# Move the four G-operand differences from the Pool engine to the Vector engine, with a new order of the Vector body

A Trainium2 kernel in raw Bass, reviewed for correctness before it was run.

## The reference

~~~python
import numpy as np
import jax
import jax.numpy as jnp
def _softmax(x, axis=-1):
    return jax.nn.softmax(x, axis=axis)
def _gelu(x):
    return jax.nn.gelu(x, approximate=True)
def _silu(x):
    return jax.nn.silu(x)
def _sigmoid(x):
    return jax.nn.sigmoid(x)
def _layernorm(x, axis=-1, eps=1e-05):
    m = jnp.mean(x, axis=axis, keepdims=True)
    v = jnp.var(x, axis=axis, keepdims=True)
    return (x - m) / jnp.sqrt(v + eps)
def _scatter_add(tgt, idx, src, axis=0):
    return tgt.at[idx].add(src)
def _segment_sum(src, seg, n):
    return jax.ops.segment_sum(src, seg, n)
kernel_name = 'mk_prb_d1_jaxref_r4_f3f054'
def setup_inputs(seed: int=0):
    np.random.seed(seed)
    _w = jnp.asarray
    def _L0_attn_setup():
        import jax, jax.numpy as jnp
        import numpy as np
        LN_EPS = 1e-05
        def _phi(x):
            return jax.nn.elu(x) + 1.0
        key = jax.random.key(seed)
        ks = jax.random.split(key, 5)
        B, N, D = (4, 2048, 256)
        s = 1.0 / np.sqrt(D)
        return {'H': jax.random.normal(ks[0], (B, N, D), dtype=jnp.float32), 'W_qkv': jax.random.normal(ks[1], (3 * D, D), dtype=jnp.float32) * s, 'b_qkv': jax.random.normal(ks[2], (3 * D,), dtype=jnp.float32) * 0.01, 'W_proj': jax.random.normal(ks[3], (D, D), dtype=jnp.float32) * s, 'b_proj': jax.random.normal(ks[4], (D,), dtype=jnp.float32) * 0.01, 'gamma': jnp.ones((D,), dtype=jnp.float32), 'beta': jnp.zeros((D,), dtype=jnp.float32)}
    _L0_attn_in = _L0_attn_setup()
    def _L0_ffn_setup():
        import jax, jax.numpy as jnp
        import numpy as np
        D_IN, D_HID = (256, 1024)
        def _ternary(key, shape):
            return jax.random.randint(key, shape, -1, 2).astype(jnp.float32)
        def _tlin(x, w, s):
            return jnp.einsum('bsi,oi->bso', x, w) * s
        key = jax.random.key(seed)
        ks = jax.random.split(key, 12)
        inv = lambda fan: 1.0 / np.sqrt(fan).astype(np.float32)
        return {'x': jax.random.normal(ks[0], (4, 512, D_IN), dtype=jnp.float32), 'w1_w': _ternary(ks[1], (D_HID, D_IN)), 'w1_s': jax.random.uniform(ks[2], (D_HID,), dtype=jnp.float32) * inv(D_IN), 'w2_w': _ternary(ks[3], (D_HID, D_IN)), 'w2_s': jax.random.uniform(ks[4], (D_HID,), dtype=jnp.float32) * inv(D_IN), 'h1_w': _ternary(ks[5], (D_HID, D_HID)), 'h1_s': jax.random.uniform(ks[6], (D_HID,), dtype=jnp.float32) * inv(D_HID), 'h2_w': _ternary(ks[7], (D_HID, D_HID)), 'h2_s': jax.random.uniform(ks[8], (D_HID,), dtype=jnp.float32) * inv(D_HID), 'w3_w': _ternary(ks[9], (D_IN, D_HID)), 'w3_s': jax.random.uniform(ks[10], (D_IN,), dtype=jnp.float32) * inv(D_HID)}
    _L0_ffn_in = _L0_ffn_setup()
    _d = {'L0_attn_H': _L0_attn_in['H'], 'L0_attn_W_qkv': _L0_attn_in['W_qkv'], 'L0_attn_b_qkv': _L0_attn_in['b_qkv'], 'L0_attn_W_proj': _L0_attn_in['W_proj'], 'L0_attn_b_proj': _L0_attn_in['b_proj'], 'L0_attn_gamma': _L0_attn_in['gamma'], 'L0_attn_beta': _L0_attn_in['beta'], 'L0_ffn_w1_w': _L0_ffn_in['w1_w'], 'L0_ffn_w1_s': _L0_ffn_in['w1_s'], 'L0_ffn_w2_w': _L0_ffn_in['w2_w'], 'L0_ffn_w2_s': _L0_ffn_in['w2_s'], 'L0_ffn_h1_w': _L0_ffn_in['h1_w'], 'L0_ffn_h1_s': _L0_ffn_in['h1_s'], 'L0_ffn_h2_w': _L0_ffn_in['h2_w'], 'L0_ffn_h2_s': _L0_ffn_in['h2_s'], 'L0_ffn_w3_w': _L0_ffn_in['w3_w'], 'L0_ffn_w3_s': _L0_ffn_in['w3_s']}
    _x0 = _d['L0_attn_H']
    _d['L0_attn_H'] = jax.random.normal(jax.random.fold_in(jax.random.key(seed), 1), (16, 512, 256), dtype=_x0.dtype)
    del _x0
    return _d
def reference(L0_attn_H, L0_attn_W_qkv, L0_attn_b_qkv, L0_attn_W_proj, L0_attn_b_proj, L0_attn_gamma, L0_attn_beta, L0_ffn_w1_w, L0_ffn_w1_s, L0_ffn_w2_w, L0_ffn_w2_s, L0_ffn_h1_w, L0_ffn_h1_s, L0_ffn_h2_w, L0_ffn_h2_s, L0_ffn_w3_w, L0_ffn_w3_s):
    def _L0_attn_ref(H, W_qkv, b_qkv, W_proj, b_proj, gamma, beta):
        import jax, jax.numpy as jnp
        import numpy as np
        LN_EPS = 1e-05
        def _phi(x):
            return jax.nn.elu(x) + 1.0
        B, N, D = H.shape
        num_heads = 16
        head_dim = D // num_heads
        residual = H
        qkv = jnp.einsum('bnd,ed->bne', H, W_qkv) + b_qkv
        qkv = qkv.reshape(B, N, 3, num_heads, head_dim).transpose(2, 0, 3, 1, 4)
        q, k, v = (qkv[0], qkv[1], qkv[2])
        q = _phi(q)
        k = _phi(k)
        kv = jnp.einsum('bhnd,bhnv->bhdv', k, v)
        k1 = k.sum(axis=2)
        qkv_out = jnp.einsum('bhnd,bhdv->bhnv', q, kv)
        qk1 = jnp.sum(q * k1[:, :, None, :], axis=-1, keepdims=True)
        out = qkv_out / jnp.clip(qk1, 1e-06, None)
        out = out.reshape(B, N, D)
        out = jnp.einsum('bnd,ed->bne', out, W_proj) + b_proj
        mu = out.mean(axis=-1, keepdims=True)
        var = out.var(axis=-1, keepdims=True)
        out = (out - mu) * jax.lax.rsqrt(var + LN_EPS) * gamma + beta
        return out + residual
    def _L0_ffn_ref(x, w1_w, w1_s, w2_w, w2_s, h1_w, h1_s, h2_w, h2_s, w3_w, w3_s):
        import jax, jax.numpy as jnp
        import numpy as np
        D_IN, D_HID = (256, 1024)
        def _ternary(key, shape):
            return jax.random.randint(key, shape, -1, 2).astype(jnp.float32)
        def _tlin(x, w, s):
            return jnp.einsum('bsi,oi->bso', x, w) * s
        h = jax.nn.silu(_tlin(x, w1_w, w1_s)) * _tlin(x, w2_w, w2_s)
        h = jax.nn.gelu(_tlin(h, h1_w, h1_s), approximate=False)
        h = jax.nn.gelu(_tlin(h, h2_w, h2_s), approximate=False)
        return _tlin(h, w3_w, w3_s)
    x = L0_attn_H
    xn = _layernorm(x, axis=-1)
    x = x + _L0_attn_ref(xn, L0_attn_W_qkv, L0_attn_b_qkv, L0_attn_W_proj, L0_attn_b_proj, L0_attn_gamma, L0_attn_beta) + _L0_ffn_ref(xn, L0_ffn_w1_w, L0_ffn_w1_s, L0_ffn_w2_w, L0_ffn_w2_s, L0_ffn_h1_w, L0_ffn_h1_s, L0_ffn_h2_w, L0_ffn_h2_s, L0_ffn_w3_w, L0_ffn_w3_s)
    return x
_drawn_inputs = setup_inputs
def setup_inputs(seed=0):
    import zlib
    import numpy as np
    out = dict(_drawn_inputs(seed))
    spreads = {'L0_attn_gamma': (1.0, 0.2), 'L0_attn_beta': (0.0, 0.1)}
    factors = {}
    for name, (base, spread) in spreads.items():
        noise = np.random.default_rng([zlib.crc32(name.encode()), seed]).standard_normal(out[name].shape)
        drawn = base * np.exp(spread * noise) if base else spread * noise
        out[name] = jnp.asarray(drawn.astype(out[name].dtype))
    for name, factor in factors.items():
        out[name] = (out[name] * factor).astype(out[name].dtype)
    return out
~~~

## The kernel before

This version passed the check below.

Parts that the change does not touch are left out, as marked.

~~~python
import concourse.bass as bass
from concourse import mybir
F32 = mybir.dt.float32
F32R = mybir.dt.float32r
U32 = mybir.dt.uint32
I32 = mybir.dt.int32
F16 = mybir.dt.float16
BF16 = mybir.dt.bfloat16
ALU = mybir.AluOpType
ACT = mybir.ActivationFunctionType
AX_X = mybir.AxisListType.X
P = 128
B, N, D = 16, 512, 256
HID = 1024
HEADS = 16
TC = N // P
DC = D // P
HC = HID // P
EPS = 1e-5
LIFT = 4096.0
F_HID = 2 * DC * HID
F_OUT = F_HID + 2 * HC * HID
W_GATE = 0
W_UP = W_GATE + DC * HID
W_OUT = W_UP + DC * HID
HK = HC // 2
HT = N // 2
BLOCK_COLS = HK * 2 * P
SETS = 4
A11, A12, A21, A22 = range(4)
PRODUCTS = 7
X_OF = {1: "B11", 2: "B21", 3: "B22", 4: "T4", 5: "T1", 6: "T2", 7: "T3"}
RAW_OF = {1: A11, 2: A12, 4: A22}
ORDER = (1, 5, 6, 7, 2, 3, 4)
PAIRED = tuple((s, i) for p in range(2) for i in ORDER for s in (2 * p, 2 * p + 1))
RING_PARTS = ((0, 1), (1, 2), (3, 2), (5, 2))
SUM_FOR = (5, 7, 6, 3)
READ_BY_SUM = {A22: 1, A21: 2, A11: 3, A12: 4}
SUM_READ_BY = {0: 3, 2: 4}
PLAIN = ((A11, "B11", "C11"), (A11, "B12", "C12"), (A21, "B11", "C21"), (A21, "B12", "C22"),
         (A12, "B21", "C11"), (A12, "B22", "C12"), (A22, "B21", "C21"), (A22, "B22", "C22"))
PLAIN_BLOCKS = (A11, A21, A12, A22)
PLAIN_BANK = ({"C11": 4, "C12": 5, "C21": 0, "C22": 1}, {"C11": 2, "C12": 3, "C21": 4, "C22": 5},
              {"C11": 0, "C12": 1, "C21": 2, "C22": 3}, {"C11": 4, "C12": 5, "C21": 1, "C22": 2})
PLAIN_PLACE = ({A11: 0, A21: 1, A12: 2, A22: 3}, {A11: 4, A21: 5, A12: 6, A22: 0},
               {A11: 1, A21: 2, A12: 3, A22: 4}, {A11: 5, A21: 6, A12: 1, A22: 2})
PLAIN_READ = ({}, {A22: (0, 1)}, {A11: (0, 3), A21: (0, 5), A12: (0, 7), A22: (1, 1)},
              {A11: (1, 3), A21: (1, 5), A12: (2, 1), A22: (2, 3)})
PLAIN_FREE = ((1, 7), (3, 7), (2, 7), (3, 3))
PLAIN_G = {"B11": 0, "B12": 2, "B21": 3, "B22": 4}
PLAIN_H = {"B11": 1, "B12": 5, "B21": 6, "B22": 0}
PLAIN_HI = ("G0B11", "G0B12", "G0B2", "G1B11", "G1B12", "G1B2", "H0B11", "H0B12", "H0B21", "H0B22", "H1B11", "H1B12",
            "H1B21", "H1B22", "O0C11", "O0C12", "O0C21", "O0C22", "O1C11", "O1C12", "O1C21", "O1C22")
PLAIN_LO = ("G0B11", "G0B12", "G1B11", "G1B12", "G0B21", "G1B21", "G0B22", "G1B22", "H0B11", "H0B12", "H0B21",
            "H0B22", "H1B11", "H1B12", "H1B21", "H1B22", "O0C11", "O0C12", "O0C21", "O0C22", "O1C11", "O1C12",
            "O1C21", "O1C22")
PLAIN_GELU = ("0C11", "0C12", "0C21", "0C22", "1C11", "1C12", "1C21", "1C22", "2C11", "2C12", "2C21", "2C22",
              "3C11", "3C12", "3C21", "3C22")
BANKS = ((4, 2, 0), (5, 3, 1)) * 2
ADDS = tuple(f"{2 * p + s}{c}" for p in range(2) for c in ("u", "w", "C22", "C12", "C21") for s in range(2))
GELUS = ("0C22", "0C11", "1C11", "1C22", "0C12", "1C12", "0C21", "1C21",
         "2C22", "3C22", "2C11", "3C11", "2C12", "3C12", "2C21", "3C21")
OUT_BANKS = (4, 0)
SLOTS = 7
A_SLOT = {"B11": 0, "T1": 1, "T3": 2, "B21": 3, "B22": 4, "T2": 5, "T4": 6}
H_SLOT = {"B11": 0, "T2": 1, "T3": 2, "B22": 3, "B21": 4, "T1": 5, "T4": 6}
VALUE_AT = {"B11": "T1", "B12": "T3", "T1": "T2", "T2": "T4", "T3": "T3", "T4": "T4", "B21": "B21", "B22": "B22"}
BLOCK_OF = {"C11": "B11", "C12": "B12", "C21": "B21", "C22": "B22"}
O_SLOT = {"C11": 0, "C12": 1, "C21": 2, "C22": 3}
V_GATE, V_UP, V_HID1, V_HID2, V_BQ = 0, HC, 2 * HC, 3 * HC, 4 * HC
V_COLS = 4 * HC + DC
R_OUT, R_GAMMA, R_BETA, R_BPROJ, R_BKV = 0, D, 2 * D, 3 * D, 4 * D
R_COLS = 6 * D
WARM_UP = 5
TURNS = B - 2
ALL_BLOCKS = SETS * (PRODUCTS + 1) * BLOCK_COLS
BLOCKS_PER_TURN, GATE_PER_TURN, OUT_PER_TURN = ALL_BLOCKS // TURNS, F_HID // TURNS, HC * D // TURNS
CHECKS = 6
CHECK_COLS = -(-(BLOCKS_PER_TURN + GATE_PER_TURN + OUT_PER_TURN) // CHECKS)
LAST_BLOCKS = BLOCKS_PER_TURN - (CHECKS - 1) * CHECK_COLS
assert 0 < LAST_BLOCKS and LAST_BLOCKS + GATE_PER_TURN + OUT_PER_TURN <= CHECK_COLS
REST = ((ALL_BLOCKS - TURNS * BLOCKS_PER_TURN, TURNS * BLOCKS_PER_TURN),
# ... lines 83 to 85 left out
GATE_ORDER = (0, 4, 1, 5, 2, 6, 3, 7)
GATE_PAIRS = 3
LO_FIRST_GROUPS = (1, 3, 6)
HI_FIRST, LO_FIRST = (0, 1), (1, 0)
(A_T0, A_T1,
 A_Q0, A_Q1,
 A_C0, A_C1, A_C2, A_C3,
 A_KV0, A_KV1,
 A_S0, A_S1, A_S2, A_S3,
 A_R0, A_R1,
 A_P0, A_P1) = range(18)
A_STEPS = A_P1 + 1
HH = HEADS // DC
VW = P + 2
KW = P + HH
HI = ("G0B11", "G0T1", "G0B2", "G0T2", "G0T4", "G1B11", "G0T3", "G1T1", "G1T2", "G1B2", "G1T3", "G1T4",
      "H0B22", "H0B11", "H1B11", "H1B22", "H0T1", "H1T1", "H0T2", "H1T2", "H0T3", "H1T3", "H0B21", "H1B21", "H0T4", "H1T4",
      "O0C22", "O1C22", "O0C11", "O1C11", "O0C12", "O1C12", "O0C21", "O1C21")
LO = ("G0B11", "G0T1", "G0T2", "G1B11", "G1T1", "G0T3", "G1T2", "G1T3", "G0B21", "G1B21", "G0B22", "G1B22", "G0T4", "G1T4",
      "H0B11", "H1B11", "H0T1", "H1T1", "H0T2", "H1T2", "H0B22", "H1B22", "H0T3", "H1T3", "H0T4", "H1T4", "H0B21", "H1B21",
      "O0C22", "O1C22", "O0C11", "O1C11", "O0C12", "O1C12", "O0C21", "O1C21")
POOL_T = ("G0T1", "G0T2", "G0T4", "G0T3", "G1T1", "G1T2", "G1T3", "G1T4")
DVE_T = ("H0T1", "H1T1", "H0T2", "H1T2", "H0T3", "H1T3", "H0T4", "H1T4")
class Count:
    def __init__(self, sem, per, credit=0, unit=1):
        self.sem, self.per, self.credit, self.unit = sem, per, credit, unit
    def at(self, t, n):
        return t * (self.per * self.unit) + (self.credit + n + 1) * self.unit
class Named(Count):
    def __init__(self, sem, names, first=1):
        super().__init__(sem, len(names), -first * len(names))
        self.names = names
    def after(self, t, name):
        return self.sem, self.at(t, self.names.index(name))
def block_kernel(nc, H, w_ffn, w_attn, vecs, rows, consts, out):
    x_dram = H.rearrange("b (c p) d -> b p c d", c=TC)
    qkv_dram = w_attn[:, 0:DC * 3 * D].rearrange("p (k o) -> p k o", k=DC)
    out_halves = out.rearrange("b (h c p) d -> (b h) p c d", h=2, p=P)
    blocks_dram = nc.dram_tensor("weight_blocks", (P, SETS * (PRODUCTS + 1) * BLOCK_COLS), F32, kind="Internal").ap()
# ... lines 125 to 204 left out
    ps = nc.alloc_psum_tensor("ps", [P, 8, N], F32)
# ... lines 206 to 236 left out
    def high_halves(weights):
        return weights.bitcast(BF16)[:, 1::2]
    def value(group, block):
        buf, slot = values(group)
        return buf[:, :, slot[VALUE_AT[block]], 1, :]
    def sem(name):
        return nc.alloc_semaphore(name)
# ... lines 244 to 293 left out
    att_ready = Count(sem("attention_step_ready"), A_STEPS)
    plain_prod = Named(sem("plain_product_ready"), tuple(f"{s}{n}" for s in range(4) for n in range(len(PLAIN))), 0)
    plain_gelu = Named(sem("plain_gelu_made"), PLAIN_GELU, 0)
    plain_hi = Named(sem("plain_hi_made"), PLAIN_HI, 0)
    plain_lo = Named(sem("plain_lo_made"), PLAIN_LO, 0)
    prod = Named(sem("product_ready"), tuple(f"{s}P{i}" for s, i in PAIRED))
    silu_made = Count(sem("silu_made"), HC)
    first_kept = Count(sem("first_product_kept"), 4, -4)
    gelu = Named(sem("gelu_made"), GELUS)
    hi = Named(sem("hi_made"), HI)
    xnT_hi = Count(sem("xnT_hi_made"), DC)
    q_read = Count(sem("q_exp_relu_made"), DC)
    ot_hi = Count(sem("attention_by_row_hi"), 2)
    k_act = Count(sem("k_exp_relu_made"), TC)
    h_made = Count(sem("gated_value_made"), HC, HC)
    add = Named(sem("products_added"), ADDS)
    lo_half = Named(sem("lo_made"), LO)
    dve_t = Named(sem("difference_made_by_dve"), DVE_T)
    pool_t = Named(sem("difference_made_by_pool"), POOL_T)
    xnT_split = Count(sem("xnT_split"), DC)
    xnT_cut = Count(sem("xnT_lo_cut_to_16_bits"), 1)
    out_read = Count(sem("output_group_read"), 2, 2)
    out_made = Count(sem("output_half_made"), 2)
    last_ready = Count(sem("last_output_first_chunk_ready"), 1)
    last_read = Count(sem("last_output_first_chunk_read"), 1)
    last_made = Count(sem("last_output_first_chunk_made"), 1)
    last_stored = Count(sem("last_output_first_chunk_stored"), 1, unit=16)
    z_made = Count(sem("z_made"), TC)
    q_made = Count(sem("q_made"), DC)
    k_made = Count(sem("k_made"), TC)
    ones_put = Count(sem("ones_beside_v"), 1)
    kv_cut = Count(sem("kv_cut_to_heads"), 2 * DC)
    den_clipped = Count(sem("denominator_clipped"), TC)
    den_inverted = Count(sem("denominators_inverted"), 2)
# ... lines 328 to 362 left out
                                    (2, "C21"): "1C11", (2, "C22"): "1C12", (3, "C11"): "1C21", (3, "C12"): "1C22",
                                    (3, "C21"): "2C12", (3, "C22"): "2C21"}[s, c])
    def plain_operand(group, block):
        buf, full, short, pair = {"G0": (ha, ha_values, ha_short, 0), "G1": (ha, ha_values, ha_short, 1),
                                  "H0": (hb, hb_values, hb_short, 0), "H1": (ha, ha_values, ha_short, 0)}[group]
        slot = (PLAIN_G if group[0] == "G" else PLAIN_H)[block]
        two = slice(2 * pair, 2 * pair + 2)
        value_slot = A_SLOT["T1"] if group[0] == "G" and block == "B11" else slot
        return buf[:, two, slot, 0, :], short[:, two, slot, 1, 0:HT], full[:, two, value_slot, 1, :]
    def hi_made(t, group, block):
        name = "B2" if group[0] == "G" and block in ("B21", "B22") else block
        return hi.after(t, group + name)
    def lo_made(t, group, block):
        return lo_half.after(t, group + block)
    def difference_made(t, group, block):
        name = group + block
        return dve_t.after(t, name) if name in DVE_T else pool_t.after(t, name)
    def value_made(t, group, block):
        which = int(group[1])
        if group[0] == "G":
            o = 2 * which + 1 + (HK if block in ("B21", "B22") else 0)
            return h_made.sem, h_made.at(t, GATE_ORDER.index(o))
        return gelu.after(t, f"{which}C{block[1:]}")
    def lo_place_free(t, group, block):
        return {"T1": lo_made(t, group, "B11"), "T2": lo_made(t, group, "T1"),
                "B21": difference_made(t, group, "T4"), "B22": difference_made(t, group, "T3")}[block]
    def halves(tmp, c):
        return tmp[:, c * D:(c + 1) * D].rearrange("p (h n) -> p h n", h=DC)
    def from_transposed(a0):
        return att_bank(A_R0 + a0).rearrange("p (sg v0 h) -> p v0 sg h", sg=16, v0=2)
    def by_row(part, a0):
        return ot[:, part].rearrange("p v0 (h sg a) -> p a v0 sg h", sg=16, a=2)[:, a0]
# ... lines 395 to 434 left out
    with block:
# ... lines 436 to 569 left out
        def _(pool):
            tt = nc.gpsimd.tensor_tensor
            nc.gpsimd.memset(ones[:], 1.0).then_inc(s_ones, 1)
            nc.gpsimd.memset(power[:], -0.5).then_inc(s_power, 1)
            nc.gpsimd.memset(ones_row[:], 1.0).then_inc(s_ones_row, 1)
            pool.wait_ge(s_power, 1)
            pool.wait_ge(s_ones_row, 1)
            def inverse_root(t, which, var, root):
                pool.wait_ge(var.sem, var.at(t, 1))
                tt(rstd[which][:], vare[which][:], power[:], ALU.pow).then_inc(root.sem, 1)
                pool.wait_ge(root.sem, root.at(t, 0))
                tt(shift[which][:], mean_neg[which][:], rstd[which][:], ALU.mult).then_inc(root.sem, 1)
            def ln1(t):
                inverse_root(t, 0, ln1_var, ln1_root)
                tt(rstd_and_one[:], rstd[0][:], ones_row[:], ALU.add).then_inc(ln1_root.sem, 1)
            def t1(t, group):
                pool.wait_ge(*value_made(t, group, "B12"))
                tt(value(group, "T1"), value(group, "B12"), value(group, "B11"), ALU.subtract).then_inc(pool_t.sem, 1)
            def t2(t, group):
                pool.wait_ge(*value_made(t, group, "B22"))
                pool.wait_ge(*difference_made(t, group, "T1"))
                tt(value(group, "T2"), value(group, "B22"), value(group, "T1"), ALU.subtract).then_inc(pool_t.sem, 1)
            def t3(t, group):
                pool.wait_ge(*value_made(t, group, "B22"))
                pool.wait_ge(*difference_made(t, group, "T1"))
                tt(value(group, "T3"), value(group, "B22"), value(group, "B12"), ALU.subtract).then_inc(pool_t.sem, 1)
            def t4(t, group):
                pool.wait_ge(*value_made(t, group, "B21"))
                pool.wait_ge(*lo_made(t, group, "T2"))
                tt(value(group, "T4"), value(group, "B21"), value(group, "T2"), ALU.subtract).then_inc(pool_t.sem, 1)
            def refill(t, turn, g):
                pool.wait_ge(*ring_part_free(t, turn, g))
                if g == 0 and turn % 2 == 1:
                    pair = (turn + 1) % SETS // 2
                    pool.wait_ge(s_copied[2 * pair], 64)
                    pool.wait_ge(s_copied[2 * pair + 1], 64)
                pool.sem_inc(refill_begun.sem, 1)
                pool.dma_start(of_ring(ring, g), part_weights((turn + 1) % SETS, g)).then_inc(ring_loaded[g].sem, 16)
            def first_block(set_, b):
                if b in PLAIN_READ[set_]:
                    of_set, old = next((i, o) for i in range(set_ - 1, -1, -1) for o in PLAIN_BLOCKS
                                       if PLAIN_PLACE[i][o] == PLAIN_PLACE[set_][b])
                    pool.wait_ge(s_sums[of_set], READ_BY_SUM[old])
                    step, n = PLAIN_READ[set_][b]
                    pool.wait_ge(*plain_prod.after(0, f"{step}{n}"))
# ... lines 615 to 631 left out
                first_block(3, A11)
                first_block(3, A21)
                ln1(1)
                inverse_root(0, 1, ln2_var, ln2_root)
                first_block(3, A12)
                first_block(3, A22)
                for n in range(4):
                    pool.wait_ge(s_stored[SETS - 1][n], 16)
                pool.wait_ge(s_sums[SETS - 1], 4)
                pool.dma_start(w_out[:], w_ffn[:, F_OUT:]).then_inc(s_w_out, 16)
                for g in (0, 2, 3, 1):
                    second_tile(g)
            def body_of(first):
                def body(t, more):
                    filling = first == 0
                    t1(t, "G0")
                    t2(t, "G0")
                    t4(t, "G0")
                    t3(t, "G0")
                    pool.wait_ge(*lo_made(t, "G1", "B11"))
                    t1(t, "G1")
                    t2(t, "G1")
                    if filling:
                        refill(t, 0, 0)
                    pool.wait_ge(*lo_made(t, "G0", "T3"))
                    t3(t, "G1")
                    t4(t, "G1")
                    if filling:
                        refill(t, 0, 1)
                        refill(t, 0, 2)
                        refill(t, 0, 3)
                        refill(t, 1, 0)
                        refill(t, 1, 1)
                    if more:
                        ln1(t + 1)
                    if filling:
                        refill(t, 1, 2)
                        refill(t, 1, 3)
                        refill(t, 2, 0)
                    inverse_root(t, 1, ln2_var, ln2_root)
                    if filling:
                        refill(t, 2, 1)
                        refill(t, 2, 2)
# ... lines 675 to 681 left out
            def prologue(t):
                for half in range(2):
                    two = slice(2 * half, 2 * half + 2)
                    pool.wait_ge(s_first_var, half + 1)
                    tt(rstd[0][:, two], vare[0][:, two], power[:, two], ALU.pow).then_inc(s_first_rstd, 1)
                pool.wait_ge(s_q_raw, 16)
                pool.dma_start(w[:], w_ffn[:, 0:F_HID]).then_inc(s_w_gate, 16)
# ... lines 689 to 693 left out
        def _(pe):
# ... lines 695 to 776 left out
            def run(first, full):
# ... lines 778 to 801 left out
                def quarter_product(t, s, i, g, part, begins=False, ends=False):
# ... lines 803 to 815 left out
                    elif s % 2 == 0:
                        pe.wait_ge(*lo_made(t, group, block_of_b))
                    for m in range(2):
                        for j in range(2):
# ... lines 820 to 883 left out
                def out_group(t, half):
# ... lines 885 to 894 left out
                    for at, (p, c, part) in enumerate(steps):
                        if part == 0:
                            pe.wait_ge(*hi_made(t, f"O{p}", c))
                        else:
                            pe.wait_ge(*lo_made(t, f"O{p}", c))
                        for m in range(2):
                            k = 2 * p + m + (HK if c in ("C21", "C22") else 0)
# ... lines 902 to 911 left out
                def last_out_group(t):
                    for i in range(2):
# ... lines 914 to 917 left out
                        for at, (p, c, part) in enumerate(steps):
                            if i == 0 and part == 0:
                                pe.wait_ge(*hi_made(t, f"O{p}", c))
                            elif i == 0:
                                pe.wait_ge(*lo_made(t, f"O{p}", c))
                            for m in range(2):
                                k = 2 * p + m + (HK if c == "C21" else 0)
# ... lines 925 to 1051 left out
        def _(act):
# ... lines 1053 to 1090 left out
            def hi_of_block(t, group, block):
                act.wait_ge(*value_made(t, group, block))
                nc.scalar.activation(hi_part(group, block), value(group, block), ACT.Copy,
                                     scale=LIFT).then_inc(hi.sem, 1)
            def hi_of_lower(t, group):
                act.wait_ge(*value_made(t, group, "B22"))
                buf, slot = operands(group)
                two = slice(slot["B21"], slot["B22"] + 1)
                nc.scalar.activation(buf[:, :, two, 0, :], values(group)[0][:, :, two, 1, :],
                                     ACT.Copy, scale=LIFT).then_inc(hi.sem, 1)
            def hi_of_difference(t, group, block):
                act.wait_ge(*difference_made(t, group, block))
                nc.scalar.activation(hi_part(group, block), value(group, block), ACT.Copy,
                                     scale=LIFT).then_inc(hi.sem, 1)
# ... lines 1105 to 1225 left out
            def body(t, more):
# ... lines 1227 to 1241 left out
                hi_of_difference(t, "G1", "T1")
                hi_of_difference(t, "G1", "T2")
                hi_of_lower(t, "G1")
                keep_first(t, 0)
                keep_first(t, 1)
                residual(t)
                hi_of_difference(t, "G1", "T3")
                hi_of_difference(t, "G1", "T4")
                rows_hi(t, 0)
                rows_hi(t, 1)
# ... lines 1252 to 1255 left out
                gelu_of(t, 1, "C22")
                hi_of_block(t, "H0", "B11")
                hi_of_block(t, "H1", "B11")
                hi_of_block(t, "H1", "B22")
                gelu_of(t, 0, "C12")
                gelu_of(t, 1, "C12")
                hi_of_difference(t, "H0", "T1")
                hi_of_difference(t, "H1", "T1")
                gelu_of(t, 0, "C21")
                gelu_of(t, 1, "C21")
                hi_of_difference(t, "H0", "T2")
                hi_of_difference(t, "H1", "T2")
                keep_first(t, 2)
                keep_first(t, 3)
                hi_of_difference(t, "H0", "T3")
                hi_of_difference(t, "H1", "T3")
                if more:
                    act.wait_ge(att_ready.sem, att_ready.at(t, A_P1))
                    ln1_apply(t + 1)
                hi_of_block(t, "H0", "B21")
                hi_of_block(t, "H1", "B21")
                hi_of_difference(t, "H0", "T4")
                hi_of_difference(t, "H1", "T4")
                if more:
                    transposed_hi(t + 1, 0)
# ... lines 1281 to 1308 left out
        def _(dve):
# ... lines 1310 to 1348 left out
            def transposed_lo(t, c):
                dve.wait_ge(xnT_hi.sem, xnT_hi.at(t, c))
                v.scalar_tensor_tensor(out=xnT[:, c, 1, :], in0=att_bank(A_T0 + c), scalar=LIFT,
                                       in1=xnT[:, c, 0, :].bitcast(F32), op0=ALU.mult,
                                       op1=ALU.subtract).then_inc(xnT_split.sem, 1)
            def cut_lo(t):
                dve.wait_ge(xnT_split.sem, xnT_split.at(t, DC - 1))
# ... lines 1356 to 1398 left out
            def rows_lo(t, a0):
                dve.wait_ge(ot_hi.sem, ot_hi.at(t, a0))
                v.tensor_tensor(by_row(1, a0), from_transposed(a0), by_row(0, a0).bitcast(F32),
                                ALU.subtract).then_inc(ot_split.sem, 1)
            def gated(t, o):
                n = GATE_ORDER.index(o)
                dve.wait_ge(silu_made.sem, silu_made.at(t, n))
                if isinstance(t, int) and t == 0 and n == 0:
                    dve.wait_ge(s_lowered, 1)
                first = A_SLOT[VALUE_AT["B11"]] if o < HK else A_SLOT[VALUE_AT["B21"]]
                two = lambda ap: ap.rearrange("p (h n) -> p h n", h=2)
                v.scalar_tensor_tensor(out=ha_values[:, o % HK, first:first + 2, 1, :], in0=two(gate_bank(o, 1)),
                                       scalar=vec[:, V_UP + o:V_UP + o + 1], in1=two(gate[:, n % 2, :]),
                                       op0=ALU.mult, op1=ALU.mult).then_inc(h_made.sem, 1)
            def lo(t, group, block, full):
                dve.wait_ge(*hi_made(t, group, block))
                if block in ("T1", "T2", "B21", "B22"):
                    dve.wait_ge(*lo_place_free(t, group, block))
                part = lo_part(group, block) if full else short_lo_part(group, block)
                v.scalar_tensor_tensor(out=part, in0=value(group, block), scalar=LIFT,
                                       in1=hi_part(group, block).bitcast(F32), op0=ALU.mult,
                                       op1=ALU.subtract).then_inc(lo_half.sem, 1)
            def lo_of_output(t, p, c, full):
                dve.wait_ge(*hi.after(t, f"O{p}{c}"))
                part = hg[p][:, :, O_SLOT[c], 1, :] if full else hg_short[p][:, :, O_SLOT[c], 1, 0:HT]
                v.scalar_tensor_tensor(out=part, in0=hg_values[p][:, :, O_SLOT[c], 1, :], scalar=LIFT,
                                       in1=hg[p][:, :, O_SLOT[c], 0, :].bitcast(F32), op0=ALU.mult,
                                       op1=ALU.subtract).then_inc(lo_half.sem, 1)
            def plain_lo_of(group, block):
                hi_half, lo_half_, full = plain_operand(group, block)
                dve.wait_ge(*plain_hi.after(0, group + ("B2" if group[0] == "G" and block[1] == "2" else block)))
                v.scalar_tensor_tensor(out=lo_half_, in0=full, scalar=LIFT, in1=hi_half.bitcast(F32), op0=ALU.mult,
                                       op1=ALU.subtract).then_inc(plain_lo.sem, 1)
            def plain_lo_of_output(p, c):
                dve.wait_ge(*plain_hi.after(0, f"O{p}{c}"))
                v.scalar_tensor_tensor(out=hg_short[p][:, :, O_SLOT[c], 1, 0:HT], in0=hg_values[p][:, :, O_SLOT[c], 1, :],
                                       scalar=LIFT, in1=hg[p][:, :, O_SLOT[c], 0, :].bitcast(F32), op0=ALU.mult,
                                       op1=ALU.subtract).then_inc(plain_lo.sem, 1)
            def difference(t, group, block, one, other):
                v.tensor_tensor(value(group, block), value(group, one), value(group, other),
                                ALU.subtract).then_inc(dve_t.sem, 1)
            def t1(t, group):
                dve.wait_ge(*value_made(t, group, "B12"))
                difference(t, group, "T1", "B12", "B11")
            def t2(t, group):
                if group == "H1":
                    dve.wait_ge(*prod.after(t, "1P4"))
                dve.wait_ge(*difference_made(t, group, "T1"))
                difference(t, group, "T2", "B22", "T1")
            def t3(t, group):
                difference(t, group, "T3", "B22", "B12")
            def t4(t, group):
                dve.wait_ge(*value_made(t, group, "B21"))
                dve.wait_ge(*lo_made(t, group, "T2"))
                difference(t, group, "T4", "B21", "T2")
            def sum_into(t, s, i, dst, kept):
                dve.wait_ge(*prod.after(t, f"{s}P{i}"))
                v.tensor_tensor(partial(s, dst), partial(s, kept), product_bank(s, i), ALU.add).then_inc(add.sem, 1)
            def add_u(t, s):
                dve.wait_ge(first_kept.sem, first_kept.at(t, s))
                if s >= 2:
                    dve.wait_ge(*gelu.after(t, f"{s - 2}C12"))
                sum_into(t, s, 6, 1, 0)
            def add_w(t, s):
                if s >= 2:
                    dve.wait_ge(*gelu.after(t, f"{s - 2}C22"))
# ... lines 1465 to 1539 left out
            def second_half_of_xn():
                dve.wait_ge(s_first_rstd, 2)
                for c in (2, 3):
                    v.tensor_scalar(xn[:, c, :], x[:, c, :], mv[0][:, c, 0:1], rstd[0][:, c:c + 1],
                                    ALU.subtract, ALU.mult).then_inc(s_xn_half, 1)
            def lower_scales():
                dve.wait_ge(s_vec, 16)
                v.tensor_scalar(vec[:, 0:4 * HC], vec[:, 0:4 * HC], 1.0 / LIFT, None, ALU.mult).then_inc(s_lowered, 1)
            def split_q_weights():
# ... lines 1549 to 1552 left out
                v.scalar_tensor_tensor(out=wqkv[:, 1, :, of_q], in0=wqkv_raw[:, :, of_q], scalar=1.0 / LIFT,
                                       in1=wqkv[:, 0, :, of_q].bitcast(F32), op0=ALU.mult,
                                       op1=ALU.subtract).then_inc(s_wq, 1)
            def split_kv_weights():
                of_kv = slice(D, 3 * D)
# ... lines 1558 to 1560 left out
                v.scalar_tensor_tensor(out=wqkv[:, 1, :, of_kv], in0=wqkv_raw[:, :, of_kv], scalar=1.0 / LIFT,
                                       in1=wqkv[:, 0, :, of_kv].bitcast(F32), op0=ALU.mult,
                                       op1=ALU.subtract).then_inc(s_wkv, 1)
            def split_proj_weights():
                dve.wait_ge(s_proj_raw, 16)
                v.tensor_copy(wproj[:, 0], wproj_raw[:]).then_inc(s_wproj, 1)
                dve.wait_ge(s_wproj, 1)
                v.tensor_tensor(wproj[:, 1], wproj_raw[:], wproj[:, 0].bitcast(F32), ALU.subtract).then_inc(s_wproj, 1)
            def sum_of_weights(i, n):
                a = {b: ring[:, PLAIN_PLACE[i][b]].bitcast(F32) for b in PLAIN_BLOCKS}
# ... lines 1571 to 1579 left out
                elif n == 1:
                    dve.wait_ge(s_first[i][A11], 16)
                    v.tensor_tensor(s3, a[A11], a[A21], ALU.subtract).then_inc(s_sums[i], 1)
                elif n == 2:
                    dve.wait_ge(s_sums[i], 1)
                    v.tensor_tensor(s2, s1, a[A11], ALU.subtract).then_inc(s_sums[i], 1)
                else:
                    dve.wait_ge(s_first[i][A12], 16)
                    dve.wait_ge(s_sums[i], 3)
                    v.tensor_tensor(s4, a[A12], s2, ALU.subtract).then_inc(s_sums[i], 1)
            def exact_sums():
                a22, a21, a11, a12 = (sums[:, k] for k in range(4))
                for i in range(SETS):
                    dve.wait_ge(exact_set.sem, exact_set.at(i, 3))
                    v.tensor_tensor(a22, a21, a22, ALU.add).then_inc(exact_sum.sem, 1)
                    v.tensor_tensor(a21, a11, a21, ALU.subtract).then_inc(exact_sum.sem, 1)
                    dve.wait_ge(exact_sum.sem, exact_sum.at(i, 1))
                    v.tensor_tensor(a11, a22, a11, ALU.subtract).then_inc(exact_sum.sem, 1)
                    dve.wait_ge(exact_sum.sem, exact_sum.at(i, 2))
                    v.tensor_tensor(a12, a12, a11, ALU.subtract).then_inc(exact_sum.sem, 1)
            def run(first):
                checking = first == 0
# ... lines 1602 to 1630 left out
                def first_body():
                    gated(0, 0)
                    gated(0, 4)
                    cut_kv(0, 0)
                    gated(0, 1)
                    cut_kv(0, 1)
                    plain_lo_of("G0", "B11")
                    gated(0, 5)
                    plain_lo_of("G0", "B12")
                    normalise(0, 0)
                    gated(0, 2)
                    sum_of_weights(0, 0)
                    gated(0, 6)
                    sum_of_weights(0, 1)
                    gated(0, 3)
                    plain_lo_of("G1", "B11")
                    gated(0, 7)
                    normalise(0, 1)
                    plain_lo_of("G1", "B12")
                    sum_of_weights(0, 2)
                    sum_of_weights(0, 3)
                    swap(0, 0)
                    swap(0, 1)
                    plain_lo_of("G0", "B21")
                    plain_lo_of("G1", "B21")
                    plain_lo_of("G0", "B22")
                    plain_lo_of("G1", "B22")
# ... lines 1658 to 1666 left out
                    sum_of_weights(1, 3)
                    plain_lo_of("H0", "B11")
                    plain_lo_of("H0", "B12")
                    plain_lo_of("H0", "B21")
                    plain_lo_of("H0", "B22")
                    ln2_stats(0)
                    ln1_stats(1)
                    plain_lo_of("H1", "B11")
                    plain_lo_of("H1", "B12")
                    sum_of_weights(2, 0)
                    sum_of_weights(2, 1)
                    plain_lo_of("H1", "B21")
                    plain_lo_of("H1", "B22")
                    sum_of_weights(2, 2)
# ... lines 1681 to 1703 left out
                    phi_q(1, 1)
                    z_step(1, 2)
                    z_step(1, 3)
                    phi_k(1, 0)
                    phi_k(1, 1)
                    phi_k(1, 2)
                    phi_k(1, 3)
                    output(0, 1)
                    clear_low()
                def body(t, more):
                    gated(t, 0)
                    gated(t, 4)
                    cut_kv(t, 0)
                    gated(t, 1)
                    cut_kv(t, 1)
                    lo(t, "G0", "B11", first > 0)
                    lo(t, "G0", "T1", first > 0)
                    gated(t, 5)
                    normalise(t, 0)
                    gated(t, 2)
                    lo(t, "G0", "T2", first > 0)
                    gated(t, 6)
                    swap(t, 0)
                    gated(t, 3)
                    lo(t, "G1", "B11", first > 0)
                    gated(t, 7)
                    normalise(t, 1)
                    lo(t, "G1", "T1", first > 0)
                    lo(t, "G0", "T3", first > 0)
                    lo(t, "G1", "T2", first > 0)
                    swap(t, 1)
                    lo(t, "G1", "T3", first > 0)
                    lo(t, "G0", "B21", first > 0)
                    lo(t, "G1", "B21", first > 0)
                    add_u(t, 0)
                    add_u(t, 1)
                    rows_lo(t, 0)
                    rows_lo(t, 1)
                    lo(t, "G0", "B22", first > 0)
                    lo(t, "G1", "B22", first > 0)
                    add_w(t, 0)
                    add_w(t, 1)
                    add_c22(t, 0)
                    add_c22(t, 1)
                    lo(t, "G0", "T4", first > 0)
                    lo(t, "G1", "T4", first > 0)
                    if more:
                        ln1_stats(t + 1)
                    lo(t, "H0", "B11", first > 0)
                    lo(t, "H1", "B11", first > 0)
                    if checking and more:
                        check_piece(t - 1, 0)
                    add_c12(t, 0)
                    add_c12(t, 1)
                    t1(t, "H0")
                    t1(t, "H1")
                    t2(t, "H0")
                    add_c21(t, 0)
                    add_c21(t, 1)
                    t2(t, "H1")
                    lo(t, "H0", "T1", first > 0)
                    lo(t, "H1", "T1", first > 0)
                    lo(t, "H0", "T2", first > 0)
                    lo(t, "H1", "T2", first > 0)
                    t3(t, "H0")
                    t3(t, "H1")
                    lo(t, "H0", "B22", first > 0)
                    lo(t, "H1", "B22", first > 0)
                    ln2_stats(t)
                    lo(t, "H0", "T3", first > 0)
                    lo(t, "H1", "T3", first > 0)
                    add_u(t, 2)
                    add_u(t, 3)
                    t4(t, "H0")
                    t4(t, "H1")
                    if checking and more:
                        check_piece(t - 1, 1)
                    lo(t, "H0", "T4", first > 0)
                    lo(t, "H1", "T4", first > 0)
                    lo(t, "H0", "B21", first > 0)
                    lo(t, "H1", "B21", first > 0)
                    if more:
                        transposed_lo(t + 1, 0)
# ... lines 1787 to 1850 left out
def kernel(**inputs):
# ... lines 1852 to 1881 left out
    args = [nc.dram_tensor(k, v.shape, _mybir.dt.from_np(v.dtype), kind="ExternalInput").ap() for k, v in arrays.items()]
    args.append(nc.dram_tensor("out_0_dram", (B, N, D), _mybir.dt.float32, kind="ExternalOutput").ap())
# ... lines 1884 to 1887 left out
~~~

## The change

The first hidden layer's operand differences T1 to T4 (groups G0 and G1) were made by GpSimd, which is slow on two-input elementwise work and shares an SBUF port pair with the Vector engine. The change issues them on the Vector engine through the `t1` to `t4` helpers that already serve the H groups. One semaphore, `dve_t`, now counts all sixteen differences of a trip. Pool keeps only the inverse roots and the ring refills, which may now start earlier.

~~~diff
--- before.py
+++ after.py
@@ -103,10 +103,9 @@
       "O0C22", "O1C22", "O0C11", "O1C11", "O0C12", "O1C12", "O0C21", "O1C21")
 LO = ("G0B11", "G0T1", "G0T2", "G1B11", "G1T1", "G0T3", "G1T2", "G1T3", "G0B21", "G1B21", "G0B22", "G1B22", "G0T4", "G1T4",
       "H0B11", "H1B11", "H0T1", "H1T1", "H0T2", "H1T2", "H0B22", "H1B22", "H0T3", "H1T3", "H0T4", "H1T4", "H0B21", "H1B21",
       "O0C22", "O1C22", "O0C11", "O1C11", "O0C12", "O1C12", "O0C21", "O1C21")
-POOL_T = ("G0T1", "G0T2", "G0T4", "G0T3", "G1T1", "G1T2", "G1T3", "G1T4")
-DVE_T = ("H0T1", "H1T1", "H0T2", "H1T2", "H0T3", "H1T3", "H0T4", "H1T4")
+DVE_T = ("G0T1", "G0T2", "G0T3", "G0T4", "G1T1", "G1T2", "G1T3", "G1T4", "H0T1", "H1T1", "H0T2", "H1T2", "H0T3", "H1T3", "H0T4", "H1T4")
 class Count:
     def __init__(self, sem, per, credit=0, unit=1):
         self.sem, self.per, self.credit, self.unit = sem, per, credit, unit
     def at(self, t, n):
@@ -308,9 +307,8 @@
     h_made = Count(sem("gated_value_made"), HC, HC)
     add = Named(sem("products_added"), ADDS)
     lo_half = Named(sem("lo_made"), LO)
     dve_t = Named(sem("difference_made_by_dve"), DVE_T)
-    pool_t = Named(sem("difference_made_by_pool"), POOL_T)
     xnT_split = Count(sem("xnT_split"), DC)
     xnT_cut = Count(sem("xnT_lo_cut_to_16_bits"), 1)
     out_read = Count(sem("output_group_read"), 2, 2)
     out_made = Count(sem("output_half_made"), 2)
@@ -374,10 +372,9 @@
         return hi.after(t, group + name)
     def lo_made(t, group, block):
         return lo_half.after(t, group + block)
     def difference_made(t, group, block):
-        name = group + block
-        return dve_t.after(t, name) if name in DVE_T else pool_t.after(t, name)
+        return dve_t.after(t, group + block)
     def value_made(t, group, block):
         which = int(group[1])
         if group[0] == "G":
             o = 2 * which + 1 + (HK if block in ("B21", "B22") else 0)
@@ -581,23 +578,8 @@
                 tt(shift[which][:], mean_neg[which][:], rstd[which][:], ALU.mult).then_inc(root.sem, 1)
             def ln1(t):
                 inverse_root(t, 0, ln1_var, ln1_root)
                 tt(rstd_and_one[:], rstd[0][:], ones_row[:], ALU.add).then_inc(ln1_root.sem, 1)
-            def t1(t, group):
-                pool.wait_ge(*value_made(t, group, "B12"))
-                tt(value(group, "T1"), value(group, "B12"), value(group, "B11"), ALU.subtract).then_inc(pool_t.sem, 1)
-            def t2(t, group):
-                pool.wait_ge(*value_made(t, group, "B22"))
-                pool.wait_ge(*difference_made(t, group, "T1"))
-                tt(value(group, "T2"), value(group, "B22"), value(group, "T1"), ALU.subtract).then_inc(pool_t.sem, 1)
-            def t3(t, group):
-                pool.wait_ge(*value_made(t, group, "B22"))
-                pool.wait_ge(*difference_made(t, group, "T1"))
-                tt(value(group, "T3"), value(group, "B22"), value(group, "B12"), ALU.subtract).then_inc(pool_t.sem, 1)
-            def t4(t, group):
-                pool.wait_ge(*value_made(t, group, "B21"))
-                pool.wait_ge(*lo_made(t, group, "T2"))
-                tt(value(group, "T4"), value(group, "B21"), value(group, "T2"), ALU.subtract).then_inc(pool_t.sem, 1)
             def refill(t, turn, g):
                 pool.wait_ge(*ring_part_free(t, turn, g))
                 if g == 0 and turn % 2 == 1:
                     pair = (turn + 1) % SETS // 2
@@ -643,21 +625,10 @@
                     second_tile(g)
             def body_of(first):
                 def body(t, more):
                     filling = first == 0
-                    t1(t, "G0")
-                    t2(t, "G0")
-                    t4(t, "G0")
-                    t3(t, "G0")
-                    pool.wait_ge(*lo_made(t, "G1", "B11"))
-                    t1(t, "G1")
-                    t2(t, "G1")
                     if filling:
                         refill(t, 0, 0)
-                    pool.wait_ge(*lo_made(t, "G0", "T3"))
-                    t3(t, "G1")
-                    t4(t, "G1")
-                    if filling:
                         refill(t, 0, 1)
                         refill(t, 0, 2)
                         refill(t, 0, 3)
                         refill(t, 1, 0)
@@ -1445,8 +1416,9 @@
                     dve.wait_ge(*prod.after(t, "1P4"))
                 dve.wait_ge(*difference_made(t, group, "T1"))
                 difference(t, group, "T2", "B22", "T1")
             def t3(t, group):
+                dve.wait_ge(*difference_made(t, group, "T1"))
                 difference(t, group, "T3", "B22", "B12")
             def t4(t, group):
                 dve.wait_ge(*value_made(t, group, "B21"))
                 dve.wait_ge(*lo_made(t, group, "T2"))
@@ -1715,24 +1687,32 @@
                     gated(t, 4)
                     cut_kv(t, 0)
                     gated(t, 1)
                     cut_kv(t, 1)
+                    t1(t, "G0")
                     lo(t, "G0", "B11", first > 0)
+                    gated(t, 5)
                     lo(t, "G0", "T1", first > 0)
-                    gated(t, 5)
+                    t2(t, "G0")
                     normalise(t, 0)
                     gated(t, 2)
+                    t3(t, "G0")
                     lo(t, "G0", "T2", first > 0)
                     gated(t, 6)
+                    t4(t, "G0")
                     swap(t, 0)
                     gated(t, 3)
+                    t1(t, "G1")
                     lo(t, "G1", "B11", first > 0)
                     gated(t, 7)
+                    lo(t, "G1", "T1", first > 0)
+                    t2(t, "G1")
                     normalise(t, 1)
-                    lo(t, "G1", "T1", first > 0)
                     lo(t, "G0", "T3", first > 0)
                     lo(t, "G1", "T2", first > 0)
                     swap(t, 1)
+                    t3(t, "G1")
+                    t4(t, "G1")
                     lo(t, "G1", "T3", first > 0)
                     lo(t, "G0", "B21", first > 0)
                     lo(t, "G1", "B21", first > 0)
                     add_u(t, 0)
~~~

## The check

The check is the build for the chip, then a run in the instruction-level simulator with its race detector on. The run must end, and the outputs must be finite and agree with the reference within bounds. The ways it can end:

A. it passes
B. a data race: two accesses to the same memory (SBUF, PSUM or DRAM) that nothing orders, a PSUM bank conflict among them
C. a semaphore race: a wait that different increments can meet, or an increment or clear that is not ordered with a wait and can change what the wait sees
D. deadlock or hang: instructions wait on each other for ever, whether the build finds the cycle, the simulator stops, or the run times out
E. NaN or inf turns up in an output or on the way
F. wrong values: finite, but they differ from the reference by more than the check allows
G. a read of memory that was never written or still holds another tile's data, or an access out of bounds
H. the build refuses the kernel: no space, an operand or instruction that the hardware rules do not allow, or a check of the builder such as low-precision accumulation
I. the chip stops the program with an error

## The review, before the run

**Counts on `dve_t`.** `DVE_T` has 16 names: G0T1–4, G1T1–4, then the H names as before. The body issues t1, t2, t3, t4 of G0, the same four of G1, then the H calls in their old order. Each call increments once, so `after(t, name)` gives (t-1)·16 + index + 1 and matches the issue order. ACT's order (G0T4 before G0T3) only waits for higher counts. Safe.

**Slots of `ha`.** For the G groups:
- B11's value is in slot 1 and B12's in slot 2.
- B21 and B22 are in slots 3 and 4.
- T1's value is in slot 5 and T2's in slot 6.
- T3 overwrites slot 2 and T4 overwrites slot 6.

T3 over B12 follows T1, through the added `dve.wait_ge(*difference_made(t, group, "T1"))`. T4 over T2 waits for `lo_made(t, group, "T2")`. `lo` of T1, T2, B21 and B22 keeps its `lo_place_free` waits. Reuse after the previous trip's PE reads still hangs on the silu → gate product chain that `gated` waits for. Safe.

**Values written by `gated`.** These are now written and read on the same engine. This code never relies on Vector program order for a read after a write:
- `gated(0, 0)` waits for `s_lowered`, which an earlier Vector instruction set.
- `sum_of_weights` waits for its own `s_sums`.
- `t2` of H0 waits for T1 of H0 although t1 of H1 stands between.

The Trainium skill's VectorE page likewise says the pipeline drain does not make such a read safe without a semaphore.

Each read of a gated value, G0 first:
- t1 reads B11 and B12 from gated(0) and gated(1). It waits `value_made(B12)`: o = 1, `GATE_ORDER` index 2. Covered.
- t4 reads B21 and waits `value_made(B21)`: o = 5, index 3. Covered.
- t2 computes B22 − T1. B22 lies in slot 4, rows 0 and 1, and row 1 comes from gated(5), index 3. The removed Pool `t2` had `pool.wait_ge(*value_made(t, group, "B22"))`. The Vector `t2` waits only for `difference_made(T1)`, which is issued before gated(5). For H this was enough, because t1's wait on gelu C12 covers C22 in `GELUS`. For G, index 2 does not cover index 3.

A transitive cover could only come from the new sequence `gated(t, 5)`, `lo(t, "G0", "T1")`, `t2(t, "G0")`. That `lo` waits for `hi` G0T1 and `lo_made` G0B11. G0B11 precedes gated(5). In the passing version `lo` G0T1 stood before gated(5) on the Vector queue, so ACT's `hi` G0T1 cannot depend on gated(5) without having deadlocked there. ACT is unchanged, so it gives no order now. The write of `ha_values[:, 1, 3:5, 1, :]` and t2's read of slot 4 are therefore unordered.

t3 of G0 also reads B22 and waits only for T1; its first visible cover, `hi` G0T2 behind G0B2, comes later. In G1, gated(7) (index 7) feeds t2, and t1 waits only for index 6.

**Deadlock.** t2 needs no ACT step beyond those before it. t4 of G0 now follows gated(6), so ACT must run silu index 5 before `hi` G0T4. That ACT order is not shown; it is likely, and t2 comes earlier anyway. G1's T3 and T4 precede the `lo` calls that need them.

**Pool.** `ln1(t + 1)` still waits for Vector statistics, which follow `lo` G1T4 and hence `residual(t)`. Refills still wait for `ring_part_free`. No remaining `pool_t` use is visible.

**Numerics and bounds.** Operands, subtraction and shapes are the same. With in-order execution the values would come out right, so wrong numbers or NaN are unlikely.

Least trusted: `t2` (and `t3`) for the G groups, reading B22 with no `h_made` wait.

A 0.14, B 0.75, C 0.02, D 0.06, E 0.005, F 0.015, G 0.005, H 0.005, I 0.00.

Forecast: B

## The result

The version failed with a data race.

~~~text
RaceCondition: Single-core race (core 0)
READ(values_a_62) without proper synchronization with prior op WRITE(values_a_62) which is DVE instruction #158, but this READ is only synchronized with DVE instructions through #157.
Prior Instruction I-7279 : DVE TensorScalarPtr wait:S[silu_made]>=R[DVE_tmp_7276] out=[dt.float32@values_a_62_set+5376:[[14336, 128], [512, 2], [1, 256]]] in=[dt.float32@ps_set+512:[[4096, 128], [1, 512]], dt.float32@vectors_56_set+13:[[34, 128], [1, 1]], dt.float32@gate_ring_92_set+512:[[1024, 128], [1, 512]]] op0=AluOpType.mult reverse0=False op1=AluOpType.mult reverse1=False apply_transpose=False is_tensor_scalar_addr=False is_scalar_tensor_tensor=True is_tensor_tensor_scan=False negate_second_output=False  update:S[gated_value_made]++1
Current Instruction I-7294 : DVE TensorTensor wait:S[difference_made_by_dve]>=R[DVE_tmp_7291] out=[dt.float32@values_a_62_set+3328:[[14336, 128], [3584, 2], [1, 256]]] in=[dt.float32@values_a_62_set+2304:[[14336, 128], [3584, 2], [1, 256]], dt.float32@values_a_62_set+2816:[[14336, 128], [3584, 2], [1, 256]]] op=AluOpType.subtract  update:S[difference_made_by_dve]++1
~~~

## The repair

A later version passed the same check. Against the failing version:

~~~diff
--- before.py
+++ after.py
@@ -1408,18 +1408,20 @@
             def difference(t, group, block, one, other):
                 v.tensor_tensor(value(group, block), value(group, one), value(group, other),
                                 ALU.subtract).then_inc(dve_t.sem, 1)
             def t1(t, group):
                 dve.wait_ge(*value_made(t, group, "B12"))
                 difference(t, group, "T1", "B12", "B11")
             def t2(t, group):
                 if group == "H1":
                     dve.wait_ge(*prod.after(t, "1P4"))
+                if group[0] == "G":
+                    dve.wait_ge(*value_made(t, group, "B22"))
                 dve.wait_ge(*difference_made(t, group, "T1"))
                 difference(t, group, "T2", "B22", "T1")
             def t3(t, group):
                 dve.wait_ge(*difference_made(t, group, "T1"))
                 difference(t, group, "T3", "B22", "B12")
             def t4(t, group):
                 dve.wait_ge(*value_made(t, group, "B21"))
                 dve.wait_ge(*lo_made(t, group, "T2"))
                 difference(t, group, "T4", "B21", "T2")
~~~

## Why

The fault is a wait that was lost when the differences changed engine. The removed Pool `t2` held two waits: `pool.wait_ge(*value_made(t, group, "B22"))` and the wait for T1. The Vector `t2` that now serves the G groups waits, for G0, only with `dve.wait_ge(*difference_made(t, group, "T1"))`, and then computes `difference(t, group, "T2", "B22", "T1")`.

The message decodes to exactly this pair. A partition row of `values_a_62` has 14336 elements: 4 rows of 3584, each with 7 slots of 2·256.

- **Write.** Offset 5376 is 3584 + 3·512 + 256, which is row 1, slot 3, part 1, two slots long. `A_SLOT` gives slot 3 to B21 and slot 4 to B22. The scalar at `vectors_56_set+13` is `V_UP + o` with `V_UP` = 8, so o = 5. The instruction is `gated(t, 5)`.
- **Read.** The first input at 2304 is 4·512 + 256, slot 4, rows 0 and 1: B22. The second at 2816 is slot 5, where T1's value lies. The output at 3328 is slot 6, T2's value. The instruction is `t2(t, "G0")`.
- **Overlap.** Row 1 of B22 is 5888 to 6143. It is the second half of the write and the second row of the read.

The new Vector body issues `t1`, `lo` G0B11, `gated(t, 5)`, `lo` G0T1, `t2`. T1 was issued before `gated(t, 5)`, so its increment says nothing of that write. The `lo` of G0T1 waits, through `lo_place_free`, for `lo_made` of G0B11, the instruction in front of `gated(t, 5)`. That fits the message: the read is ordered through #157, and the write is #158. That #157 is the `lo` of G0B11 is an inference from code order; the message does not name it.

`t1` waits for `value_made(B12)`, which is o = 1 at `GATE_ORDER` index 2, while o = 5 stands at index 3. So t1's wait is one increment short of covering B22.

The helper had been enough for the H groups. There `t1` waits for gelu C12, and in `GELUS` both `"0C22"` and `"1C22"` precede `"0C12"` and `"1C12"`. In `GATE_ORDER` B22's last piece comes after B12's.

The repair adds `if group[0] == "G":` and `dve.wait_ge(*value_made(t, group, "B22"))`. For G0 this waits for index 3 of `h_made`, the semaphore that `gated` increments on completion; for G1 it waits for o = 7 at index 7. The read is therefore really ordered behind the write, so this cures the race and does not merely quiet the check. `t3` also reads B22 with only a T1 wait. It follows `t2` on the same queue, so the new wait covers it too. The H calls are unchanged.

Nothing else in the change had to go. The merged `DVE_T`, the single semaphore, the slimmer Pool body, the wait added to `t3` and the new Vector order all stay in the version that passed.

In G1, `t1` waits for index 6 and `gated(t, 7)` gives index 7, so the visible code has the same gap. The run stopped at the first report, so a race there, or in `t3`, was not shown by a run. The message gives no loop trip, and none is claimed here.

## On a chip

Harm on a chip is not shown and looks unlikely: the Trainium skill's VectorE page measured stale same-engine reads between two consecutive Vector instructions, and found that one intervening Vector instruction removes them. Here `lo(t, "G0", "T1", first > 0)` stands between `gated(t, 5)` and `t2(t, "G0")`. The page gives no guarantee for this spacing, so the missing order remains a real gap in the program; the failing version was not run on a chip.

## The review in hindsight

The review forecast B and named the reported pair, `gated(t, 5)` against `t2` of G0 on B22 in slot 4, row 1. The deciding step was to compare the deleted Pool helper's waits with the Vector helper's and then put numbers on the remaining cover: "For G, index 2 does not cover index 3." It also explained why the same helper had been sound for H.

It then closed the one way out, an order passing through ACT. In the passing version `lo` G0T1 stood before `gated(t, 5)`, so `hi` G0T1 could not depend on that write without a deadlock there. The tool's "only synchronized with DVE instructions through #157" agrees.

One support has a limit that the review did not give. The review cites the VectorE page for the point that the drain does not make such a read safe, which the page does say, but the page's measurement is of consecutive instructions, and here a `lo` intervenes. The forecast did not need it: the review had already shown from `s_lowered`, `s_sums` and T1 of H0 that this code waits for same-engine reads.

## What to carry to other kernels

When work moves to another engine and reuses a helper already there, list every wait of the deleted code and find, for each that orders two accesses to the same memory, a wait in the new path or an index that covers it. A helper that is sound for one group may rest on that group's production order, so recompute the indices for the new group. Under this race detector, being later on the same Vector queue does not order a read behind a write; look for an explicit drain between them or a wait that reaches the writer's completion, on its own increment or through an order that can be traced back to it.
